# A change to a kernel

A Trainium2 kernel in raw Bass. Each change is traced through the code before it is run; then its result is given, and at the end why.

## The inputs

From the reference program:

~~~python
kernel_name = 'mk_conv_preact_d2_conv_nchw192_8ced0e'
~~~

The reference program's inputs, by name, type and shape:

~~~text
x: float32 [4, 192, 256, 256]
L0_conv_w_proj: float32 [192, 192]
L0_conv_fft_filter: float32 [192, 1, 1, 8, 5]
L1_conv_conv1_w: float32 [48, 192]
L1_conv_mag_s_w: float32 [16, 16, 3, 3]
L1_conv_mag_s_b: float32 [16]
L1_conv_mag_f_w: float32 [16, 16]
L1_conv_mag_f_b: float32 [16]
L1_conv_mag_w: float32 [16, 16]
L1_conv_mag_b: float32 [16]
L1_conv_pha_w: float32 [16, 16]
L1_conv_pha_b: float32 [16]
L1_conv_conv_0_w: float32 [16, 16]
L1_conv_conv_0_b: float32 [16]
L1_conv_conv_1_w: float32 [16, 16]
L1_conv_conv_1_b: float32 [16]
L1_conv_conv2_w: float32 [192, 48]
~~~

## The kernel

This version passes the check below. Parts that the changes do not touch are left out, as marked.

~~~python
import math
from contextlib import ExitStack
import numpy as np
import concourse.bass as bass
from concourse import mybir
ALU = mybir.AluOpType
ACT = mybir.ActivationFunctionType
F32 = mybir.dt.float32
U8 = mybir.dt.uint8
P = 128
NB, C, SIDE = 4, 192, 256
HC = C // 2
PATCH = 8
STRIPES = SIDE // PATCH
# ... lines 15 to 18 left out
C0 = 16
C1 = 48
BLK = 8
NFREQ = SIDE // 2 + 1
# ... lines 23 to 25 left out
def frft_matrix():
# ... lines 27 to 32 left out
    mid = slice(n_ - 1, 3 * n_ - 2)
# ... lines 34 to 49 left out
def patch_basis():
    y, x = np.meshgrid(np.arange(PATCH), np.arange(PATCH), indexing="ij")
    basis, taps = [], []
    for kx in range(PATCH // 2 + 1):
        for ky in range(PATCH):
# ... lines 55 to 63 left out
            basis.append(np.cos(phase) * norm)
            taps.append(tap)
            if not alone:
                basis.append(np.sin(phase) * norm)
                taps.append(tap)
# ... lines 69 to 71 left out
def constants():
# ... lines 73 to 87 left out
    band = lambda off: (u[:, None] == np.arange(BLK)[None, :] + off).astype(float)
    out = {
# ... lines 90 to 98 left out
        "c_rfft": two_rows(np.concatenate([cos[:, :NFREQ], -sin[:, :NFREQ]], 1)),
        "c_irfft": np.stack([back_re, back_im], 1),
        "c_rep": np.tile(np.eye(C0), (1, BLK)),
        "c_band": np.stack([band(-1), band(0), band(1),
                            (u[:, None] == BLK - 1) * (np.arange(BLK)[None, :] == 0) * 1.0,
                            (u[:, None] == 0) * (np.arange(BLK)[None, :] == BLK - 1) * 1.0], 1),
    }
    return {n: np.ascontiguousarray(v, dtype=np.float32) for n, v in out.items()}
class Core:
# ... lines 108 to 111 left out
    def sbuf(self, stack, name, shape, dtype=F32):
        self.tensors += 1
        return stack.enter_context(self.nc.sbuf_tensor(f"{name}_{self.tensors}", shape, dtype))
    def psum(self, stack, name, shape):
        self.tensors += 1
        return stack.enter_context(self.nc.psum_tensor(f"{name}_{self.tensors}", shape, F32))
# ... lines 118 to 121 left out
def bcast(ap, axis, n):
    shape = list(ap.shape)
    view = ap.unsqueeze(axis)
    return view.to_broadcast(shape[:axis] + [n] + shape[axis:])
# ... lines 126 to 130 left out
class InputNorm:
    def __init__(self, k, st):
# ... lines 133 to 137 left out
        self.pair = k.sbuf(st, "stat_pair", [P, 2])
# ... lines 139 to 158 left out
    def load(self, eng, loaded, m, j, slot):
        eng.wait_ge(self.chunk_done, m * STAT_CHUNKS + j + 1)
        eng.dma_start(self.ring[:, slot, :], self.xv[m, j]).then_inc(loaded[slot], 16)
    def wait_chunk(self, dve, loaded, before, j_half, slot):
        dve.wait_ge(loaded[slot], before * (STAT_CHUNKS // 2 * 16) + j_half * 16 + 16)
    def records(self, j, slot, first, last):
        for r in range(first, last):
# ... lines 166 to 180 left out
    def quarter_spread(self, dve, m):
        v = self.nc.vector
        dve.wait_ge(self.mm, m * 3 + 1)
        v.tensor_copy(self.pair[:, 0:1], self.ps_mean)
        self.link(dve, m, 2, v.tensor_tensor(self.dev[:, :], self.mv[:, 0:1], self.ps_mean, ALU.subtract))
        self.link(dve, m, 3, v.tensor_tensor(self.dev[:, :], self.dev[:, :], self.dev[:, :], ALU.mult))
        self.link(dve, m, AT_PAIR, v.tensor_tensor(self.pair[:, 1:2], self.dev[:, :], self.mv[:, 1:2], ALU.add))
    def pe_channels(self, pe, m):
        pe.wait_ge(self.chain, m * CHAIN + AT_PAIR)
        for h in range(2):
            ins = self.nc.tensor.matmul(self.ps_chan[:, h, :], self.avg_ch[:, h * HC:(h + 1) * HC],
                                        self.pair[:, :], start=True, stop=True)
# ... lines 193 to 220 left out
    def bias(self, dve, m):
        dve.wait_ge(self.mm, m * 3 + 3)
        for h in range(2):
            ins = self.nc.vector.tensor_scalar(self.k.bias0[:, h, bass.ds(m, 1)], self.ps_bias[:, h:h + 1],
                                               self.flat[:, h:h + 1], -1.0, ALU.mult, ALU.mult)
        self.link(dve, m, CHAIN, ins)
def first_statistics(k, norm):
    nc, d = k.nc, k.dram
    with ExitStack() as st:
# ... lines 230 to 237 left out
        with nc.Block() as block:
            @block.sync
            def _(sp):
                with sp.Fori(0, STAT_CHUNKS // 2) as j:
# ... lines 242 to 244 left out
            def _(dve):
                dve.sem_inc(norm.chunk_done, 2)
                with dve.Fori(0, STAT_CHUNKS // 2) as j:
# ... lines 248 to 260 left out
            def _(act):
                for dst, src in loads:
                    act.dma_start(dst, src).then_inc(consts, 16)
# ... lines 264 to 271 left out
def patch_filter(k, norm):
# ... lines 273 to 279 left out
    with ExitStack() as st:
# ... lines 281 to 297 left out
        with nc.Block() as block:
            @block.sync
            def _(sp):
                for slot in range(SLOTS):
                    sp.dma_start(xt[:, slot, :, :], xv[0, slot]).then_inc(loaded[slot], 16)
                def turn(n, i, load_n, load_i):
                    for slot in range(SLOTS):
                        sp.wait_ge(measured, n * GPI + i * BODY + slot * GPS + GPS)
                        sp.dma_start(x1v[n, i * SLOTS + slot], xt[:, slot, :, :]).then_inc(stored[slot], 16)
                        if load_n is not None:
# ... lines 308 to 310 left out
                with sp.Fori(0, NB - 1) as n:
                    with sp.Fori(0, LAST) as i:
                        turn(n, i, n, i + 1)
                    turn(n, LAST, n + 1, 0)
                with sp.Fori(0, LAST) as i:
# ... lines 316 to 320 left out
            def _(pool):
                with pool.Fori(1, NB) as m:
                    with pool.Fori(0, STAT_CHUNKS // 2) as j:
# ... lines 324 to 326 left out
            def _(pe):
# ... lines 328 to 358 left out
                def image(n, more):
# ... lines 360 to 363 left out
                    with pe.Fori(0, STRIPES // SLOTS - 1) as i:
# ... lines 365 to 382 left out
                with pe.Fori(0, NB - 1) as n:
# ... lines 384 to 386 left out
            def _(act):
# ... lines 388 to 395 left out
                def turn(n, i, tail, more):
                    for at in range(BODY):
# ... lines 398 to 402 left out
                        if q >= GPS // 2 and (more or not tail or slot < SLOTS - 1):
# ... lines 404 to 406 left out
                            for piece in (2 * q - GPS, 2 * q - GPS + 1):
                                to_tiles(to, piece)
# ... lines 409 to 414 left out
                with act.Fori(0, NB - 1) as n:
                    with act.Fori(0, LAST) as i:
                        turn(n, i, False, True)
                    turn(n, LAST, True, True)
                with act.Fori(0, LAST) as i:
# ... lines 420 to 422 left out
            def _(dve):
# ... lines 424 to 431 left out
                def add_x(n, g, at):
                    dve.wait_ge(o_made, n * GPI + g + 1 + O_MADE)
                    slot, q = at // GPS % SLOTS, at % GPS
                    for h in range(2):
                        part = xt[:, slot, h, :].rearrange("c (y x) -> c y x", y=PATCH)[:, :, q * COLS:(q + 1) * COLS]
                        ins = nc.vector.scalar_tensor_tensor(
                            out=part, in0=o_ps[:, h, :].rearrange("c (y x) -> c y x", y=PATCH),
                            scalar=k.bias0[:, h, bass.ds(n, 1)], in1=part, op0=ALU.add, op1=ALU.add)
# ... lines 440 to 447 left out
                def ahead(n, i, at):
                    if isinstance(i, int):
                        chunk, part = at // 2, at % 2
                        pieces = ((0, 3), (3, 6))[part]
                        if chunk >= SLOTS:
                            return
                    else:
                        chunk, part = at // GPS, at % GPS
                        pieces = ((0, 2), (2, 3), (3, 5), (5, 6))[part]
                    if part == 0:
                        norm.wait_chunk(dve, norm.loaded_ahead, n, i * (SLOTS // 2) + chunk // 2, chunk % 2)
                    norm.records(i * SLOTS + chunk, chunk % 2, *pieces)
                def image(n, more):
                    times_filter(n, 0, 0)
                    with dve.Fori(0, STRIPES // SLOTS - 1) as i:
# ... lines 463 to 489 left out
                with dve.Fori(0, NB - 1) as n:
# ... lines 491 to 495 left out
def mixing_weights(k):
    nc, d = k.nc, k.dram
    N_SMALL = TAPS + 3
    with ExitStack() as st:
# ... lines 500 to 502 left out
        first = k.sbuf(st, "conv1_first", [C0, C])
# ... lines 504 to 509 left out
        band = k.sbuf(st, "band", [P, 5, BLK])
# ... lines 511 to 536 left out
        loads = [(conv_s[:, :, :], d["mag_s_w"].rearrange("m c a b -> m c (a b)")),
                 (mag_t[:, :], d["mag_w_t"]), (mag_f[:, :], d["mag_f_w"]), (first[:, :], d["conv1_w"][0:C0, :]),
# ... lines 539 to 545 left out
        with nc.Block() as block:
            @block.sync
            def _(sp):
                for dst, src in loads:
                    sp.dma_start(dst, src).then_inc(consts, 16)
# ... lines 551 to 556 left out
            def _(dve):
# ... lines 558 to 604 left out
                def place(dst, small_index, band_index):
                    return v.tensor_tensor(dst.rearrange("p (u o) -> p u o", u=BLK),
                                           bcast(wide[:, small_index, :], 1, BLK),
                                           bcast(band[:, band_index, :], 2, C0), ALU.mult)
                for dy in range(3):
                    link(place(k.mix[:, IN_BLOCK + dy, :], dy * 3 + 1, 1))
                    for dx in (0, 2):
                        link(place(part[:, :], dy * 3 + dx, dx))
                        link(v.tensor_tensor(k.mix[:, IN_BLOCK + dy, :], k.mix[:, IN_BLOCK + dy, :], part[:, :],
                                             ALU.add))
                    link(place(k.mix[:, FROM_PREV + dy, :], dy * 3 + 0, 3))
                    link(place(k.mix[:, FROM_NEXT + dy, :], dy * 3 + 2, 4))
                for i in range(3):
                    link(place(k.mix[:, OUTER + i, :], TAPS + i, 1))
# ... lines 619 to 629 left out
            def _(pe):
# ... lines 631 to 640 left out
                for h in range(2):
                    ins = t.matmul(ps_w0[:, h, :], first[:, h * HC:(h + 1) * HC], conv0_t[:, :], start=True, stop=True)
# ... lines 643 to 661 left out
def give_credits(k):
    d = k.dram
    tables = ((k.frft, "c_frft"), (k.ifrft, "c_ifrft"), (k.dft, "c_dft"), (k.irfft, "c_irfft"), (k.eye, "c_eye"))
    with k.nc.Block() as block:
        @block.sync
        def _(sp):
            tabled = k.sem("tables_loaded")
            for table, name in tables:
                sp.dma_start(table[(slice(None),) * len(table.shape)], d[name]).then_inc(tabled, 16)
# ... lines 671 to 691 left out
def rows_and_output(k, rn, on):
    nc, d = k.nc, k.dram
    F, R = 2 * SIDE, 2 * NFREQ
# ... lines 695 to 697 left out
    with ExitStack() as st:
        if rn is not None:
# ... lines 700 to 704 left out
            r_sb = k.sbuf(st, "rows_r", [P, 2, R])
# ... lines 706 to 710 left out
            stage = [(f_sb, f_ps, F), (r_sb, r_ps, R), (i_sb, i_ps, SIDE)]
        if on is not None:
# ... lines 713 to 727 left out
        rows_v = [d[name].rearrange("n (s y) c f -> n s (y c) f", y=PATCH) for name in ("t_f", "t_r", "r_0")]
# ... lines 729 to 731 left out
        with nc.Block() as block:
            @block.sync
            def _(sp):
                if rn is not None:
                    sp.dma_start(rfft[:, :, :], d["c_rfft"]).then_inc(consts, 16)
                with sp.Fori(0, TURNS) as i:
                    for slot in range(SLOTS):
                        if rn is not None:
                            sp.wait_ge(conv_made, rn * STRIPES + i * SLOTS + slot + 1 - SLOTS + CONV_MADE)
                            sp.dma_start(xt[:, slot, :, :], x1v[rn, i * SLOTS + slot]).then_inc(loaded[slot], 16)
                        if on is not None:
# ... lines 743 to 753 left out
            def _(pe):
# ... lines 755 to 761 left out
                def conv1(i, slot, other=None):
# ... lines 763 to 765 left out
                    for y in range(PATCH):
# ... lines 767 to 773 left out
                        if other is not None and y < SUMS:
# ... lines 775 to 789 left out
                if rn is None:
                    with pe.Fori(0, TURNS) as i:
# ... lines 792 to 794 left out
                else:
                    pe.wait_ge(consts, rn * 16 + 16)
                    conv1(0, 0)
                    with pe.Fori(0, LAST) as i:
                        for slot in range(SLOTS):
                            conv1(i + (slot + 1) // SLOTS, (slot + 1) % SLOTS, None if on is None else (i, slot))
                            rows(i, slot)
                    for slot in range(SLOTS):
                        if slot + 1 < SLOTS:
                            conv1(LAST, slot + 1, None if on is None else (LAST, slot))
                        elif on is not None:
# ... lines 806 to 809 left out
            def _(dve):
# ... lines 811 to 826 left out
                if rn is None:
                    with dve.Fori(0, TURNS) as i:
                        for slot in range(SLOTS):
                            sums(i, slot)
                else:
                    move_conv1(0, 0)
                    with dve.Fori(0, LAST) as i:
                        for slot in range(SLOTS):
                            if on is not None:
                                sums(i, slot)
                            move_conv1(i + (slot + 1) // SLOTS, (slot + 1) % SLOTS)
                    for slot in range(SLOTS):
                        if on is not None:
# ... lines 840 to 843 left out
            def _(act):
                with act.Fori(0, TURNS) as i:
                    for slot in range(SLOTS):
                        if on is not None:
# ... lines 848 to 852 left out
                        if rn is not None:
                            s = rn * STRIPES + i * SLOTS + slot
                            act.wait_ge(rows_made, s + 1 + ROWS_MADE)
                            for b, (sb, ps, w) in enumerate(stage):
# ... lines 857 to 860 left out
                            for b, (sb, ps, w) in enumerate(stage):
                                act.dma_start(rows_v[b][rn, i * SLOTS + slot],
                                              sb[:, slot % 2, :]).then_inc(stored[b][slot % 2], 16)
                if rn is not None:
                    for b in range(3):
                        for slot in range(2):
                            act.wait_ge(stored[b][slot], rn * (8 * STRIPES) + 8 * STRIPES + STORED)
                if on is not None:
                    for slot in range(SLOTS):
                        act.wait_ge(o_stored[slot], on * (TURNS * 32) + TURNS * 32 + O_STORED)
                act.sem_inc(k.sem("r_in_dram"), 1)
N_F = 33
N_R = 17
F_RUNS = ((0, 5, 0), (5, 23, LO), (28, 4, HI), (32, 1, SIDE - BLK))
R_LAST = NFREQ - BLK
IN_LAST = HI - (LO + 22 * BLK)
OUT_LAST = LO - 4 * BLK
MAGIC = 1.5 * 2.0**23
TURN = 6.2831850
FRFT, DFT, IFRFT, IRFFT = range(4)
def paired(eng, first, count, body):
    if count > 2:
        with eng.Fori(0, count // 2) as i:
            for p in range(2):
                body(i * 2 + p, (first + p) % 2)
    else:
        for j in range(count // 2 * 2):
            body(j, (first + j) % 2)
    if count % 2:
        body(count - 1, (first + count - 1) % 2)
def spectra(k, n):
    nc, d = k.nc, k.dram
    COLS_A_F, COLS_A_R, COLS_C_F, COLS_C_R = 0, N_F, N_F + N_R, N_F + N_R + STRIPES
    N_COLS = N_F + N_R + 2 * STRIPES
    N_ROOT = N_F + N_R + STRIPES
# ... lines 896 to 902 stand in the diff
        mag = k.sbuf(st, "magnitude", [P, N_F, SIDE])
        half_tan = k.sbuf(st, "half_tangent", [P, N_F, SIDE])
        left = k.sbuf(st, "real_negative", [P, N_F, SIDE], U8)
        frft, ifrft, dft, irfft, eye = k.frft, k.ifrft, k.dft, k.irfft, k.eye
        quarter, ones = k.quarter, k.ones
        cols = k.sbuf(st, "cols", [P, 2, 2, 2, P])
        squares = k.sbuf(st, "squares", [P, 2, 2 * SIDE])
        angle = k.sbuf(st, "half_angle", [P, 2, SIDE])
        work = k.sbuf(st, "work", [P, SIDE])
        phase = k.sbuf(st, "phase", [P, 2, SIDE])
        mixed_mag = k.sbuf(st, "mixed_mag", [P, SIDE])
        turns = k.sbuf(st, "turns", [P, SIDE])
        whole = k.sbuf(st, "whole_turns", [P, SIDE])
        rest = k.sbuf(st, "rest", [P, 2, 2, SIDE])
        wave = k.sbuf(st, "wave", [P, 2, 2, SIDE])
        flat = wave
        flip = k.sbuf(st, "flipped", [P, 2, 2, 2, P])
        out_sb = k.sbuf(st, "out_rows", [P, 2, 2 * SIDE])
        cols_ps = k.psum(st, "ps_cols", [P, 2, 2 * SIDE])
        mix_ps = k.psum(st, "ps_mix", [P, 2, 2, SIDE])
        flip_ps = k.psum(st, "ps_flip", [P, 2, 2, P])
        back_ps = k.psum(st, "ps_back", [P, 2 * SIDE])
        S = lambda name: k.sem("c_" + name)
        plane_in = S("plane_in")
        staged, made, squared, added, rooted, freed, chain_a = (
            S(n) for n in ("staged", "made", "squared", "added", "rooted", "freed", "chain_a"))
        angled, phased, mixed, turned, waved, formed, flipped, spread, backed, rowed = (
            S(n) for n in ("angled", "phased", "mixed", "turned", "waved", "formed", "flipped", "spread",
                           "backed", "rowed"))
        chain_phase, chain_turn = S("chain_phase"), S("chain_turn")
        lifted, halved = S("lifted"), S("halved")
        sent = [S("sent0"), S("sent1")]
        nyquist_sent = S("nyquist_sent")
        MADE, FREED, LIFTED, HALVED, PHASED, MIXED, TURNED, WAVED, FLIPPED, BACKED, SPREAD, ROWED, FORMED, SENT = (
            CREDIT["c_" + s] for s in ("made", "freed", "lifted", "halved", "phased", "mixed", "turned", "waved", "flipped", "backed",
                                       "spread", "rowed", "formed", "sent0"))
        plane_f = lambda h: plane[:, h, :].rearrange("p (c r w) -> p r w c", c=C0, r=2)
        plane_back = lambda h: mag[:, 0:STRIPES, :].rearrange("p b x -> p (b x)").rearrange(
            "p (c r w) -> p r w c", c=C0, r=2)
        plane_r = lambda h: plane[:, h, 0:C0 * 2 * NFREQ].rearrange("p (c r w) -> p r w c", c=C0, r=2)
        flat_f = d["w_f"].rearrange("n u c f -> n (u c) f")
# ... lines 944 to 950 stand in the diff
        with nc.Block() as block:
            @block.sync
            def _(sp):
# ... lines 954 to 969 stand in the diff
                        store(22, 1, hi=IN_LAST * C0)
                    elif first == 28:
                        paired(sp, 28, 4, store)
                    else:
                        store(0, 0, lo=(HI + 4 * BLK - u0) * C0)
                def store_r(j, slot):
                    sp.wait_ge(rowed, n * N_MIX + N_F + j + 1 + ROWED)
                    sp.dma_start(flat_r[n, bass.ds(j * (BLK * C0), P), :], out_sb[:, slot, :]).then_inc(sent[slot], 16)
                sp.wait_ge(rowed, n * N_MIX + N_F + 1 + ROWED)
                sp.dma_start(flat_r[n, 0:P, 0:SIDE], out_sb[:, 1, 0:SIDE]).then_inc(sent[1], 16)
                sp.dma_start(flat_r[n, C0:P, SIDE:2 * SIDE], out_sb[C0:P, 1, SIDE:2 * SIDE]).then_inc(nyquist_sent, 16)
                paired(sp, N_F + 1, N_R - 2, lambda j, slot: store_r(j + 1, slot))
                sp.wait_ge(rowed, n * N_MIX + N_MIX + ROWED)
                sp.dma_start(flat_r[n, 0:C0, SIDE:2 * SIDE], out_sb[P - C0:P, 1, 0:SIDE]).then_inc(sent[1], 16)
                def store_c(j, slot):
# ... lines 985 to 1001 stand in the diff
                        src = source(h)[:, :, bass.ds(pos, BLK), :]
                        if h == 0:
                            ins = nc.gpsimd.tensor_tensor(dst, src, bcast(bcast(ones[:, :], 1, BLK), 1, 2), ALU.mult)
                        else:
# ... lines 1006 to 1012 stand in the diff
                paired(pool, COLS_C_R, STRIPES, lambda j, slot: stage(n, COLS_C_R + j, slot, plane_back, 1, j * BLK, 4))
            @block.tensor
            def _(pe):
                mm = nc.tensor.matmul
                wide = {FRFT: (frft, SIDE, 0), DFT: (dft, 3 * SIDE, 2 * SIDE), IFRFT: (ifrft, SIDE, 0)}
                def columns(n, number, slot, transform):
                    pe.wait_ge(staged, n * N_COLS + number + 1)
                    if transform in (FRFT, DFT):
                        pe.wait_ge(lifted, n * N_MIX + number - 1 + LIFTED)
                    else:
                        pe.wait_ge(freed, n * N_C + (number - N_MIX) - 1 + FREED)
                    if transform == IRFFT:
                        for ri in range(2):
                            ins = mm(cols_ps[:, slot, 0:SIDE], cols[:, slot, 0, ri, :], irfft[:, ri, :],
                                     start=(ri == 0), stop=(ri == 1))
                    else:
                        table, re, im = wide[transform]
                        for h in range(2):
                            for ri, at in enumerate((re, im)):
# ... lines 1032 to 1038 stand in the diff
                    if kind in ("first", "inner", "last"):
                        rows = IN_LAST * C0 if kind == "last" else P
                        terms = [(rows, IN_BLOCK, b)]
                        if kind != "first":
                            terms.append((P, FROM_PREV, b - 1))
                        if kind != "last":
# ... lines 1045 to 1050 stand in the diff
                        for lo, hi in ((0, LO), (HI, SIDE)):
                            mm(out(lo, hi), k.mix[:, OUTER, :], mag[:, b, lo:hi], start=True, stop=True)
# ... lines 1053 to 1062 stand in the diff
                        for ri in range(2):
# ... lines 1064 to 1069 stand in the diff
                        for ri, at in enumerate((re, im)):
                            ins = mm(back_ps[:, :], flip[:, slot, h, ri, :], table[:, h, at:at + 2 * SIDE],
                                     start=(h + ri == 0), stop=(h + ri == 2))
                    ins.then_inc(backed, 1)
# ... lines 1074 to 1080 stand in the diff
                step_f(5, 1, "first")
# ... lines 1082 to 1096 stand in the diff
                paired(pe, COLS_C_F, STRIPES, lambda j, slot: columns(n, COLS_C_F + j, slot, IFRFT))
                paired(pe, COLS_C_R, STRIPES, lambda j, slot: columns(n, COLS_C_R + j, slot, IRFFT))
            @block.scalar
            def _(act):
                a = nc.scalar.activation
                def root(n, number, slot, dst, out=None, j=None):
                    act.wait_ge(made, n * N_COLS + number + 1 + MADE)
                    if out is None:
                        act.wait_ge(halved, n * N_MIX + number - 1 + HALVED)
                    a(squares[:, slot, :], cols_ps[:, slot, :], ACT.Square).then_inc(squared, 1)
                    if out is None:
                        a(flat[:, slot, :, :], cols_ps[:, slot, :].rearrange("p (r x) -> p r x", r=2),
                          ACT.Copy).then_inc(lifted, 1)
                    else:
                        act.wait_ge(sent[slot], sent_before(n, out, j, slot))
                    act.wait_ge(added, n * N_ROOT + number + 1)
                    if out is None:
                        act.wait_ge(lifted, n * N_MIX + number + 1 + LIFTED)
                        a(squares[:, slot, SIDE:2 * SIDE], flat[:, slot, 0, :], ACT.Abs)
                    a(dst, squares[:, slot, 0:SIDE], ACT.Sqrt).then_inc(rooted, 1)
                def half_angle(n, b, slot, base):
                    act.wait_ge(phased, n * N_MIX + base + b - 1 + PHASED)
                    a(angle[:, slot, :], half_tan[:, b, :], ACT.Arctan).then_inc(angled, 1)
                def waves(n, b, slot):
                    act.wait_ge(turned, n * N_MIX + b + 1 + TURNED)
                    act.wait_ge(flipped, n * N_MIX + b - 1 + FLIPPED)
                    a(wave[:, slot, 0, :], rest[:, slot, 1, :], ACT.Sin, scale=-TURN, bias=quarter[:, :])
                    a(wave[:, slot, 1, :], rest[:, slot, 0, :], ACT.Sin, scale=TURN).then_inc(waved, 1)
                def move_flip(n, b, slot):
                    act.wait_ge(flipped, n * N_MIX + b + 1 + FLIPPED)
                    act.wait_ge(backed, n * N_MIX + b - 1 + BACKED)
                    a(flip[:, slot, :, :, :], flip_ps[:, :, :, :], ACT.Copy).then_inc(spread, 1)
                def move_back(n, base, j, slot, nyquist=False):
                    act.wait_ge(backed, n * N_MIX + base + j + 1 + BACKED)
                    act.wait_ge(sent[slot], sent_before(n, base, j, slot))
                    if nyquist:
                        act.wait_ge(nyquist_sent, n * 16 + 16)
                    a(out_sb[:, slot, :], back_ps[:, :], ACT.Copy).then_inc(rowed, 1)
                for first, count, u0 in F_RUNS:
                    paired(act, first, count,
                           lambda j, slot: root(n, first + j, slot, mag[:, first + j, :]))
                def turn_f(b, slot, ahead=True):
                    waves(n, b, slot)
                    move_back(n, 0, b - 1, 1 - slot)
# ... lines 1141 to 1147 stand in the diff
                half_angle(n, 2, 0, 0)
                move_flip(n, 0, 0)
                paired(act, 1, 30, lambda j, slot: turn_f(j + 1, slot))
                turn_f(31, 1, False)
                turn_f(32, 0, False)
# ... lines 1153 to 1162 stand in the diff
                    if ahead:
                        half_angle(n, j + 2, slot, N_F)
                    move_flip(n, N_F + j, slot)
                half_angle(n, 0, 1, N_F)
                half_angle(n, 1, 0, N_F)
                waves(n, N_F, 1)
# ... lines 1169 to 1175 stand in the diff
                move_back(n, N_F, 16, 1, nyquist=True)
                def root_back(j, slot):
                    root(n, COLS_C_F + j, slot, out_sb[:, slot, 0:SIDE], out=OUT_C_F, j=j)
                for j in range(2):
                    root_back(j, j)
                act.wait_ge(mixed, n * N_MIX + N_MIX + MIXED)
# ... lines 1182 to 1190 stand in the diff
                def add_squares(n, number, slot):
                    dve.wait_ge(squared, n * N_ROOT + number + 1)
                    v.tensor_tensor(squares[:, slot, 0:SIDE], squares[:, slot, 0:SIDE],
                                    squares[:, slot, SIDE:2 * SIDE], ALU.add).then_inc(added, 1)
                def negative(n, number, slot, b):
                    dve.wait_ge(lifted, n * N_MIX + number + 1 + LIFTED)
                    v.tensor_scalar(left[:, b, :], flat[:, slot, 0, :], 0.0, None, ALU.is_lt)
                def polar(n, number, slot, b, more=True):
                    dve.wait_ge(rooted, n * N_ROOT + number + 1)
                    dve.wait_ge(halved, n * N_MIX + number + HALVED)
                    link = n * (2 * N_MIX) + number * 2
                    v.scalar_tensor_tensor(out=work[:, :], in0=squares[:, slot, SIDE:2 * SIDE], scalar=1e-30,
                                           in1=mag[:, b, :], op0=ALU.max, op1=ALU.add).then_inc(chain_a, 1)
                    if more:
                        add_squares(n, number + 1, 1 - slot)
                    dve.wait_ge(chain_a, link + 1)
                    v.reciprocal(work[:, :], work[:, :]).then_inc(chain_a, 1)
                    if more:
                        negative(n, number + 1, 1 - slot, b + 1)
                    dve.wait_ge(chain_a, link + 2)
                    v.tensor_tensor(half_tan[:, b, :], flat[:, slot, 1, :], work[:, :],
                                    ALU.mult).then_inc(halved, 1)
                def polar_all(n, first, count):
                    add_squares(n, first, first % 2)
                    negative(n, first, first % 2, 0)
                    paired(dve, first, count - 1, lambda j, slot: polar(n, first + j, slot, j))
                    polar(n, first + count - 1, (first + count - 1) % 2, count - 1, more=False)
                def full_angle(n, b, slot, base):
                    dve.wait_ge(angled, n * N_MIX + base + b + 1)
                    dve.wait_ge(mixed, n * N_MIX + base + b - 1 + MIXED)
                    dve.wait_ge(phased, n * N_MIX + base + b + PHASED)
                    link = (n * N_MIX + base + b) * 3
# ... lines 1223 to 1231 left out
                    v.scalar_tensor_tensor(out=phase[:, slot, :], in0=angle[:, slot, :], scalar=2.0,
                                           in1=work[:, :], op0=ALU.mult, op1=ALU.add).then_inc(phased, 1)
                def turn_of(n, b, slot, row):
                    dve.wait_ge(mixed, n * N_MIX + b + 1 + MIXED)
                    dve.wait_ge(waved, n * N_MIX + b - 1 + WAVED)
                    dve.wait_ge(formed, n * N_MIX + b + FORMED)
                    link = (n * N_MIX + b) * 3
                    if row is None:
                        v.tensor_scalar(mixed_mag[:, :], mix_ps[:, slot, 0, :],
                                        k.mix_bias[:, B_FOURIER:B_FOURIER + 1], None, ALU.add)
                        shift = k.mix_bias[:, B_FOURIER_TURNS:B_FOURIER_TURNS + 1]
                    else:
                        v.tensor_tensor(mixed_mag[:, :], mix_ps[:, slot, 0, :], k.bias_row[:, row, :], ALU.add)
                        shift = k.mix_bias[:, B_ANGLE:B_ANGLE + 1]
                    v.tensor_scalar(turns[:, :], mix_ps[:, slot, 1, :], 1 / (2 * math.pi), shift, ALU.mult,
                                    ALU.add).then_inc(chain_turn, 1)
                    dve.wait_ge(chain_turn, link + 1)
                    v.tensor_scalar(whole[:, :], turns[:, :], MAGIC, MAGIC, ALU.add,
                                    ALU.subtract).then_inc(chain_turn, 1)
                    dve.wait_ge(chain_turn, link + 2)
                    v.tensor_tensor(rest[:, slot, 0, :], turns[:, :], whole[:, :],
                                    ALU.subtract).then_inc(chain_turn, 1)
                    dve.wait_ge(chain_turn, link + 3)
                    v.scalar_tensor_tensor(out=rest[:, slot, 1, :], in0=rest[:, slot, 0, :], scalar=-1.0,
                                           in1=rest[:, slot, 0, :], op0=ALU.mult, op1=ALU.max).then_inc(turned, 1)
                def form(n, b, slot):
                    dve.wait_ge(waved, n * N_MIX + b + 1 + WAVED)
                    v.tensor_tensor(wave[:, slot, :, :], wave[:, slot, :, :], bcast(mixed_mag[:, :], 1, 2),
                                    ALU.mult).then_inc(formed, 1)
                def turn(n, base, j, slot, row, ahead=True):
                    turn_of(n, base + j, slot, row)
                    form(n, base + j, slot)
# ... lines 1264 to 1269 stand in the diff
                paired(dve, 5, 23, lambda j, slot: turn(n, 0, j + 5, slot, 0))
                paired(dve, 28, 3, lambda j, slot: turn(n, 0, j + 28, slot, 1))
# ... lines 1272 to 1277 stand in the diff
                turn(n, N_F, 14, 1, None, ahead=True)
                turn(n, N_F, 15, 0, None, ahead=False)
                turn(n, N_F, 16, 1, None, ahead=False)
                def sum_squares(j, slot):
                    dve.wait_ge(squared, n * N_ROOT + COLS_C_F + j + 1)
                    v.tensor_tensor(squares[:, slot, 0:SIDE], squares[:, slot, 0:SIDE],
                                    squares[:, slot, SIDE:2 * SIDE], ALU.add).then_inc(added, 1)
# ... lines 1285 to 1295 stand in the diff
        k.mix2 = k.sbuf(k.stack, "mix_conv2", [2 * C1, 3, P])
        k.mix = k.sbuf(k.stack, "mix", [P, TAPS + 3, P])
        k.mix_bias = k.sbuf(k.stack, "mix_bias", [P, 5])
        k.bias_row = k.sbuf(k.stack, "bias_row", [P, 2, SIDE])
        k.w1 = k.sbuf(k.stack, "w_conv1", [HC, NB, 2, C1])
        k.conv1_row = k.sbuf(k.stack, "conv1_row", [P, NB, C1])
        k.quarter = k.sbuf(k.stack, "quarter_turn", [P, 1])
        k.ones = k.sbuf(k.stack, "ones_channels", [P, C0])
        with ExitStack() as first:
            k.basis = k.sbuf(first, "basis", [P, 2, P])
            k.avg_c = k.sbuf(first, "avg_group", [HC, HC])
            k.gain = k.sbuf(first, "gain", [P, C])
            k.w_proj = k.sbuf(first, "w_proj", [HC, NB, 2, C])
            k.bias0 = k.sbuf(first, "bias0", [HC, 2, NB])
            k.x1_recs = k.sbuf(first, "x1_recs", [HC, NB, 2, STRIPES, QUADS, 6])
            with ExitStack() as both:
                norm = InputNorm(k, both)
                first_statistics(k, norm)
                patch_filter(k, norm)
            mixing_weights(k)
        k.frft = k.sbuf(k.stack, "frft", [P, 2, 3 * SIDE])
        k.ifrft = k.sbuf(k.stack, "ifrft", [P, 2, 3 * SIDE])
        k.dft = k.sbuf(k.stack, "dft", [P, 2, 5 * SIDE])
        k.irfft = k.sbuf(k.stack, "irfft", [P, 2, SIDE])
        k.eye = k.sbuf(k.stack, "eye", [P, P])
        give_credits(k)
        rows_and_output(k, 0, None)
        with nc.Fori(0, NB - 1) as n:
            spectra(k, n)
            rows_and_output(k, n + 1, n)
        spectra(k, NB - 1)
# ... lines 1327 to 1339 left out
SCRATCH = {
    "x1": [NB, C, SIDE, SIDE],
    "t_f": [NB, SIDE, C0, 2 * SIDE], "t_r": [NB, SIDE, C0, 2 * NFREQ],
    "w_f": [NB, SIDE, C0, 2 * SIDE], "w_r": [NB, P, C0, 2 * SIDE],
    "r_0": [NB, SIDE, C0, SIDE], "r_f": [NB, SIDE, C0, SIDE], "r_r": [NB, SIDE, C0, SIDE],
}
def kernel(**inputs):
# ... lines 1347 to 1351 left out
    dram = {n: nc.dram_tensor(n, a.shape, mybir.dt.from_np(a.dtype), kind="ExternalInput").ap()
            for n, a in arrays.items()}
    for n, shape in SCRATCH.items():
        dram[n] = nc.dram_tensor(n, shape, F32).ap()
    dram["out"] = nc.dram_tensor("out", [NB, C, SIDE, SIDE], F32, kind="ExternalOutput").ap()
# ... lines 1357 to 1359 left out
~~~

## The check

Each version is built for the chip and then run in the instruction-level simulator with its race detector on. The run must end, and the outputs must be finite and agree with the reference within bounds. A version can fail by a data race, a semaphore race, a deadlock, NaN or inf, wrong values, a read of memory that it has not written, or a refusal by the build. The simulator fills memory that was never written with NaN and refuses most reads of bytes that still belong to an earlier tile. The race detector takes semaphore waits and drains, with what follows from them, as order. Queue order serves between TensorE's matmuls and transposes, except in the row-tile case below; on another engine it does not order a compute instruction's write after an earlier compute instruction's read, whatever the distance. It also counts as data races, when nothing orders them, two engines on one PSUM bank and 32-partition quadrant, reads included; two matmuls from different row tiles of one tiling mode into one bank and quadrant; and two Pool instructions in which different Q7 cores both read or both write the same 16 partitions, the cores being counted from each operand's start partition. A wait on an engine's compute instruction covers its earlier compute instructions. Most reads of SBUF or PSUM bytes last written under another tensor's name are refused, padding included.

## Change 1, to the kernel above

~~~diff
--- before.py
+++ after.py
@@ -896,7 +896,7 @@
     N_MIX = N_F + N_R
     N_C = 2 * STRIPES
     OUT_C_F, OUT_C_R = N_MIX, N_MIX + STRIPES
-    N_OUT = N_MIX + 2 * STRIPES
+    N_OUT = N_MIX + STRIPES + STRIPES // 2
     assert N_COLS % 2 == 0 and N_MIX % 2 == 0 and N_OUT % 2 == 0
     with ExitStack() as st:
         plane = k.sbuf(st, "plane", [P, 2, C0 * 2 * SIDE])
@@ -944,7 +944,16 @@
         flat_r = d["w_r"].rearrange("n u c f -> n (u c) f")
         rows_f = d["r_f"].rearrange("n y c x -> n (y c) x")
         rows_r = d["r_r"].rearrange("n y c x -> n (y c) x")
+        PIECES_T_R, PIECES_W_F, PIECES_W_R = 4, 8, 4
+        FIRST_W = 64
+        THERE = [32, 64]
+        for pieces in (PIECES_T_R, PIECES_W_F, PIECES_W_R):
+            THERE.append(THERE[-1] + 16 * pieces)
         half_rows = lambda name, n: d[name][n].rearrange("(h u) c f -> u h (c f)", h=2)
+        def load_piece(eng, dst, src, piece, pieces, width):
+            size = C0 // pieces * width
+            at = (slice(None),) * (len(src.shape) - 1) + (bass.ds(piece * size, size),)
+            eng.dma_start(dst[at], src[at]).then_inc(plane_in, 16)
         def sent_before(n, out, j, slot):
             p = (slot - out) % 2
             return n * (N_OUT // 2 * 16) + (j - p) * 8 + (out + p - slot) // 2 * 16 + SENT
@@ -954,16 +963,21 @@
                 def rows_out(n, out, j, slot, dst, lo=0, hi=P):
                     sp.dma_start(dst, out_sb[lo:hi, slot, 0:dst.shape[-1]]).then_inc(sent[slot], 16)
                 sp.wait_ge(made, n * N_COLS + MADE)
-                sp.dma_start(plane[:, :, :], half_rows("t_f", n)).then_inc(plane_in, 16)
+                for lo, hi in ((0, FIRST_W), (FIRST_W, SIDE)):
+                    for h in range(2):
+                        sp.dma_start(plane[:, h, :].rearrange("p (f w) -> p f w", w=SIDE)[:, :, lo:hi],
+                                     half_rows("t_f", n)[:, h].rearrange("p (f w) -> p f w", w=SIDE)[:, :, lo:hi]
+                                     ).then_inc(plane_in, 16)
                 sp.wait_ge(made, n * N_COLS + COLS_A_R + MADE)
-                sp.dma_start(plane[:, :, 0:C0 * 2 * NFREQ], half_rows("t_r", n)).then_inc(plane_in, 16)
                 for first, count, u0 in F_RUNS:
                     def store(j, slot, first=first, u0=u0, lo=0, hi=P):
                         b = first + j
                         sp.wait_ge(rowed, n * N_MIX + b + 1 + ROWED)
                         rows_out(n, b, 0, slot, flat_f[n, bass.ds((u0 + j * BLK) * C0 + lo, hi - lo), :], lo, hi)
                     if first == 0:
-                        paired(sp, 0, 4, store)
+                        for j in range(4):
+                            load_piece(sp, plane, half_rows("t_r", n), j, PIECES_T_R, 2 * NFREQ)
+                            store(j, j % 2)
                         store(4, 0, hi=OUT_LAST * C0)
                     elif first == 5:
                         paired(sp, 5, 22, store)
@@ -985,17 +999,18 @@
                     sp.wait_ge(rooted, n * N_ROOT + COLS_C_F + j + 1)
                     sp.dma_start(rows_f[n, bass.ds(j * P, P), :], out_sb[:, slot, 0:SIDE]).then_inc(sent[slot], 16)
                 paired(sp, OUT_C_F, STRIPES, store_c)
-                def store_cr(j, slot):
-                    sp.wait_ge(freed, n * N_C + STRIPES + j + 1 + FREED)
-                    sp.dma_start(rows_r[n, bass.ds(j * P, P), :], out_sb[:, slot, 0:SIDE]).then_inc(sent[slot], 16)
-                paired(sp, OUT_C_R, STRIPES, store_cr)
+                def store_cr(pair, slot):
+                    sp.wait_ge(freed, n * N_C + STRIPES + pair * 2 + 2 + FREED)
+                    sp.dma_start(rows_r[n, bass.ds(pair * (2 * P), 2 * P), :].rearrange("(b p) x -> p b x", b=2),
+                                 out_sb[:, slot, :].rearrange("p (b x) -> p b x", b=2)).then_inc(sent[slot], 16)
+                paired(sp, OUT_C_R, STRIPES // 2, store_cr)
                 for slot in range(2):
                     sp.wait_ge(sent[slot], n * (N_OUT // 2 * 16) + N_OUT // 2 * 16 + SENT)
                 sp.sem_inc(S("in_dram"), 1)
             @block.gpsimd
             def _(pool):
                 def stage(n, number, slot, source, halves, pos, planes):
-                    pool.wait_ge(plane_in, n * 64 + planes * 16)
+                    pool.wait_ge(plane_in, n * THERE[4] + THERE[planes])
                     pool.wait_ge(made, n * N_COLS + number - 1 + MADE)
                     for h in range(halves):
                         dst = cols[:, slot, h, :, :].rearrange("p r (u c) -> p r u c", c=C0)
@@ -1006,7 +1021,8 @@
                             ins = nc.gpsimd.tensor_copy(dst, src)
                     ins.then_inc(staged, 1)
                 for first, count, u0 in F_RUNS:
-                    paired(pool, first, count, lambda j, slot: stage(n, first + j, slot, plane_f, 2, u0 + j * BLK, 1))
+                    paired(pool, first, count, lambda j, slot: stage(n, first + j, slot, plane_f, 2, u0 + j * BLK,
+                                                                          0 if first == 0 else 1))
                 paired(pool, COLS_A_R, 16, lambda j, slot: stage(n, COLS_A_R + j, slot, plane_r, 2, j * BLK, 2))
                 stage(n, COLS_A_R + 16, 1, plane_r, 2, R_LAST, 2)
                 paired(pool, COLS_C_F, STRIPES, lambda j, slot: stage(n, COLS_C_F + j, slot, plane_f, 2, j * BLK, 3))
@@ -1032,7 +1048,7 @@
                                 ins = mm(cols_ps[:, slot, :], cols[:, slot, h, ri, :],
                                          table[:, h, at:at + 2 * SIDE], start=(h + ri == 0), stop=(h + ri == 2))
                     ins.then_inc(made, 1)
-                def mix(n, b, slot, kind, base=0):
+                def mix(n, b, slot, kind, base=0, between=None):
                     pe.wait_ge(phased, n * N_MIX + base + b + 1 + PHASED)
                     pe.wait_ge(turned, n * N_MIX + base + b - 1 + TURNED)
                     out = lambda lo, hi: mix_ps[:, slot, 0, lo:hi]
@@ -1045,6 +1061,8 @@
                             terms.append((P, FROM_NEXT, b + 1))
                         todo = [(r, w + dy, at, dy) for r, w, at in terms for dy in (1, 0, 2)]
                         for i, (r, w, at, dy) in enumerate(todo):
+                            if i == len(todo) // 2:
+                                between()
                             lo, hi = LO + (dy == 0), HI - (dy == 2)
                             mm(out(lo, hi), k.mix[0:r, w, :], mag[0:r, at, lo + dy - 1:hi + dy - 1],
                                start=(i == 0), stop=(i == len(todo) - 1))
@@ -1053,10 +1071,12 @@
                     else:
                         w = FOURIER if kind == "fourier" else OUTER
                         mm(out(0, SIDE), k.mix[:, w, :], mag[:, b, :], start=True, stop=True)
+                        if between is not None:
+                            between()
                     w = FOURIER if kind == "fourier" else ANGLE
                     mm(mix_ps[:, slot, 1, :], k.mix[:, w, :], phase[:, slot, :],
                        start=True, stop=True).then_inc(mixed, 1)
-                def back(n, b, slot, table, re, im):
+                def to_partitions(n, b, slot):
                     pe.wait_ge(formed, n * N_MIX + b + 1 + FORMED)
                     pe.wait_ge(spread, n * N_MIX + b + SPREAD)
                     for h in range(2):
@@ -1064,6 +1084,7 @@
                             ins = nc.tensor.transpose(flip_ps[:, h, ri, :], wave[:, slot, ri, h * P:(h + 1) * P],
                                                       eye[:, :])
                     ins.then_inc(flipped, 1)
+                def back(n, b, slot, table, re, im):
                     pe.wait_ge(spread, n * N_MIX + b + 1 + SPREAD)
                     pe.wait_ge(rowed, n * N_MIX + b + ROWED)
                     for h in range(2):
@@ -1074,7 +1095,7 @@
                 for first, count, u0 in F_RUNS:
                     paired(pe, first, count, lambda j, slot: columns(n, first + j, slot, FRFT))
                 def step_f(b, slot, kind):
-                    mix(n, b, slot, kind)
+                    mix(n, b, slot, kind, between=lambda: to_partitions(n, b - 1, 1 - slot))
                     back(n, b - 1, 1 - slot, ifrft, SIDE, 0)
                 mix(n, 0, 0, "outer")
                 paired(pe, 1, 4, lambda j, slot: step_f(j + 1, slot, "outer"))
@@ -1082,15 +1103,17 @@
                 paired(pe, 6, 21, lambda j, slot: step_f(j + 6, slot, "inner"))
                 step_f(27, 1, "last")
                 paired(pe, 28, 5, lambda j, slot: step_f(j + 28, slot, "outer"))
+                to_partitions(n, N_F - 1, 0)
                 back(n, N_F - 1, 0, ifrft, SIDE, 0)
                 paired(pe, COLS_A_R, 16, lambda j, slot: columns(n, COLS_A_R + j, slot, DFT))
                 columns(n, COLS_A_R + 16, 1, DFT)
                 mix(n, 0, 1, "fourier", base=N_F)
                 def step_r(j, slot):
-                    mix(n, j, slot, "fourier", base=N_F)
+                    mix(n, j, slot, "fourier", base=N_F, between=lambda: to_partitions(n, N_F + j - 1, 1 - slot))
                     back(n, N_F + j - 1, 1 - slot, dft, SIDE, 0)
                 paired(pe, N_F + 1, 15, lambda j, slot: step_r(j + 1, slot))
                 step_r(16, 1)
+                to_partitions(n, N_F + 16, 1)
                 back(n, N_F + 16, 1, dft, SIDE, 0)
                 pe.wait_ge(lifted, n * N_MIX + N_MIX + LIFTED)
                 pe.sem_inc(S("a_is_over"), 1)
@@ -1141,7 +1164,7 @@
                     if ahead:
                         half_angle(n, b + 2, slot, 0)
                     move_flip(n, b, slot)
-                act.wait_ge(halved, n * N_MIX + N_F + HALVED)
+                act.wait_ge(halved, n * N_MIX + 2 + HALVED)
                 half_angle(n, 0, 0, 0)
                 half_angle(n, 1, 1, 0)
                 waves(n, 0, 0)
@@ -1153,10 +1176,11 @@
                 move_back(n, 0, 32, 0)
                 paired(act, COLS_A_R, 16, lambda j, slot: root(n, COLS_A_R + j, slot, mag[:, j, :]))
                 root(n, COLS_A_R + 16, 1, mag[:, 16, :])
-                act.wait_ge(halved, n * N_MIX + N_MIX + HALVED)
+                act.wait_ge(halved, n * N_MIX + N_F + 2 + HALVED)
                 for slot in range(2):
                     act.wait_ge(sent[slot], n * (N_OUT // 2 * 16) + (N_F + 1 - slot) // 2 * 16 + SENT)
-                act.dma_start(plane[:, :, :], half_rows("w_f", n)).then_inc(plane_in, 16)
+                w_f_piece = lambda piece: load_piece(act, plane, half_rows("w_f", n), piece, PIECES_W_F, 2 * SIDE)
+                w_f_piece(0)
                 def turn_r(j, slot, ahead=True, nyquist=True):
                     waves(n, N_F + j, slot)
                     move_back(n, N_F, j - 1, 1 - slot, nyquist=nyquist)
@@ -1169,7 +1193,11 @@
                 half_angle(n, 2, 1, N_F)
                 move_flip(n, N_F, 1)
                 turn_r(1, 0, nyquist=False)
-                paired(act, N_F + 2, 12, lambda j, slot: turn_r(j + 2, slot))
+                w_f_piece(1)
+                with act.Fori(2, PIECES_W_F) as piece:
+                    turn_r(piece * 2 - 2, 1)
+                    w_f_piece(piece)
+                    turn_r(piece * 2 - 1, 0)
                 turn_r(14, 1, ahead=True)
                 turn_r(15, 0, ahead=False)
                 turn_r(16, 1, ahead=False)
@@ -1182,9 +1210,13 @@
                 for slot in range(2):
                     act.wait_ge(sent[slot], n * (N_OUT // 2 * 16) + N_MIX // 2 * 16 + SENT)
                 act.wait_ge(nyquist_sent, n * 16 + 16)
-                act.dma_start(mag[:, 0:STRIPES, :].rearrange("p b x -> p (b x)"),
-                              d["w_r"][n].rearrange("u c f -> u (c f)")).then_inc(plane_in, 16)
-                paired(act, COLS_C_F + 2, STRIPES - 2, lambda j, slot: root_back(j + 2, slot))
+                for piece in range(PIECES_W_R):
+                    load_piece(act, mag[:, 0:STRIPES, :].rearrange("p b x -> p (b x)"),
+                               d["w_r"][n].rearrange("u c f -> u (c f)"), piece, PIECES_W_R, 2 * SIDE)
+                    for j in range(2):
+                        root_back(2 + piece * 2 + j, j)
+                DONE = 2 + 2 * PIECES_W_R
+                paired(act, COLS_C_F + DONE, STRIPES - DONE, lambda j, slot: root_back(j + DONE, slot))
             @block.vector
             def _(dve):
                 v = nc.vector
@@ -1264,6 +1296,7 @@
                     if ahead:
                         full_angle(n, j + 2, slot, base)
                 polar_all(n, 0, N_F)
+                dve.wait_ge(halved, n * N_MIX + N_F + HALVED)
                 full_angle(n, 0, 0, 0)
                 full_angle(n, 1, 1, 0)
                 paired(dve, 0, 5, lambda j, slot: turn(n, 0, j, slot, 1))
@@ -1272,6 +1305,7 @@
                 turn(n, 0, 31, 1, 1, ahead=False)
                 turn(n, 0, 32, 0, 1, ahead=False)
                 polar_all(n, COLS_A_R, N_R)
+                dve.wait_ge(halved, n * N_MIX + N_MIX + HALVED)
                 full_angle(n, 0, 1, N_F)
                 full_angle(n, 1, 0, N_F)
                 paired(dve, N_F, 14, lambda j, slot: turn(n, N_F, j, slot, None))
@@ -1285,11 +1319,13 @@
                     dve.wait_ge(added, n * N_ROOT + COLS_C_F + j + 1)
                     dve.sem_inc(freed, 1)
                 paired(dve, COLS_C_F, STRIPES, sum_squares)
-                def move_row(j, slot):
-                    dve.wait_ge(made, n * N_COLS + COLS_C_R + j + 1 + MADE)
-                    dve.wait_ge(sent[slot], sent_before(n, OUT_C_R, j, slot))
-                    v.tensor_copy(out_sb[:, slot, 0:SIDE], cols_ps[:, slot, 0:SIDE]).then_inc(freed, 1)
-                paired(dve, COLS_C_R, STRIPES, move_row)
+                def move_rows(pair, slot):
+                    for p in range(2):
+                        dve.wait_ge(made, n * N_COLS + COLS_C_R + pair * 2 + p + 1 + MADE)
+                        if p == 0:
+                            dve.wait_ge(sent[slot], sent_before(n, OUT_C_R, pair, slot))
+                        v.tensor_copy(out_sb[:, slot, p * SIDE:(p + 1) * SIDE], cols_ps[:, p, 0:SIDE]).then_inc(freed, 1)
+                paired(dve, OUT_C_R, STRIPES // 2, move_rows)
 def build(nc, dram):
     k = Core(nc, dram)
     with k.stack:
~~~

### Trace

1. Hunks in order.
- `N_OUT` goes from 114 to 98.
- `THERE` and `load_piece` are added on `plane_in`.
- The t_f load becomes four DMAs on sp. The t_r load becomes four pieces placed between the first stores.
- `store_cr` writes two row blocks per DMA from `out_sb`.
- `stage` waits on `THERE[planes]`, with index 0 for the first run.
- `mix` takes `between`, and `to_partitions` is split out of `back` (`flip_ps`, `wave`).
- On act, the `halved` waits are lowered, w_f goes in eight pieces and w_r in four.
- On dve, two `halved` waits are added and `move_row` becomes `move_rows`.

2. Totals of `plane_in`. `THERE` starts [32, 64] and then adds 64, 128 and 64, giving [32, 64, 128, 256, 320]. The increments per image are 4·16, 4·16, 8·16 and 4·16, which is 320. The base `n * THERE[4]` matches.

3. Does the first part of t_f hold all that the first run reads? The run is (0, 5, 0), so the positions are 0, 8, 16, 24 and 32, and the highest column is 39. `FIRST_W` is 64. The view `(f w)` with w=256 agrees with `(c r w)`. By area the split is sound.

4. What does the wait at 32 prove? sp issues four DMAs back to back: (0:64, h=0), (0:64, h=1), (64:256, h=0), (64:256, h=1). Each has `.then_inc(plane_in, 16)`, and no wait stands between them. Pool's first stage at n=0 waits `plane_in >= 0 + 32` and then reads columns 0:8 of both halves. The Trainium skill's DMA page says that a DMA's increments come from up to 16 engines that finish independently. It adds that with two DMAs in flight on one semaphore, a wait can pass before the earlier one has landed. Here 64 increments may be pending at the wait for 32. For example, 12 from DMA 1, 12 from DMA 2, 4 from DMA 3 and 4 from DMA 4 reach 32 with both first parts incomplete. Different increments can meet the wait, and nothing before pool's read closes this. The other wait in front of it, `made >= number - 1 + MADE`, concerns `cols` only.

5. Do the other `plane_in` thresholds share this? The wait at 64 is the total of the four. t_r is issued after `made` reaches COLS_A_R, which implies staged F columns and so 64 reached; its reader waits for all 128. w_f is issued on act after the `root` calls of the R columns, whose `made` implies 128, and its reader waits for 256. w_r follows `root_back(0)`, whose column needed 256, and its reader waits for 320. Next image's t_f follows `made` of all columns. Only the 32 threshold is a partial sum over DMAs in flight.

6. Overwrites of `plane`. t_r pieces come after all F columns are made, so pool's reads are over. w_f pieces come after act saw `made` for COLS_A_R + 16, so pool's t_r reads are over. The w_f source rows are covered by the `sent` waits. The act loop `Fori(2, 8)` runs turn_r(2) to turn_r(13), slots 1 and 0, twelve turns as before. These hold.

7. Lowered `halved` waits. half_angle 0 and 1 read `half_tan` 0 and 1, covered by +2. half_angle(2) waits for `phased` of 1, made after dve's new wait for the full `halved` count. `waves` writes `wave`, which is also `flat`, after `turned`, again behind that dve wait. `work` is rewritten by full_angle after the same wait, so the polar reads are done. The removed order is replaced.

8. PE order. Take b=10 inner: three terms give nine matmuls, and at i=4 `to_partitions(9)` waits formed 10 and spread 9. form(9) needs waved 10, and waves(9) needs turned of 9, which needs mixed of 9, already issued. move_flip(8) needs flipped of 8 and backed of 7, both earlier. No cycle appears. "first" and "last" have two terms, six matmuls and `between` at i=3. The call mix(n, 0, 0, "outer") has None and is guarded. The transposes go to `flip_ps`, one 2 KiB bank apart from `mix_ps`, so the open accumulation keeps its written-bits. The final `to_partitions` calls (32 slot 0, 16 slot 1) precede their `back`.

9. Output rows. OUT_C_R is 82. sent_before for pair 0 slot 0 gives 41·16, which is 25 + 16 stores. The last pair 15 on slot 1 gives p=1, 14·8 = 7·16 more, 48·16, then the end wait is 49·16. `store_cr` waits freed for pair·2+2, so both copies are done. `cols_ps[:, p]` matches since COLS_C_R is 82, even. DRAM rows for 16 pairs are 4096. This agrees.

10. w_r pieces go into `mag` after `mixed` reaches N_MIX, and the root_back calls 2 to 9, then 10 to 31 write `out_sb` only. Slots alternate from 0. Nothing new there.

11. Weighing. Everything but step 4 closes. The wait for 32 is met first, at image 0, before any new output. It may be met by increments of the wrong DMAs on a schedule that the hardware allows. The kernel elsewhere keeps a separate `nyquist_sent` for a second DMA in flight, which fits the danger. Data staleness would be a consequence; the fault itself is the ambiguous wait, so a semaphore race is the likeliest report. Some doubt remains over whether the detector takes DMAs of one queue as ordered in completion, in which case the version would pass.

Verdict before the run: it fails with a semaphore race (chance of passing: 20 in 100).

### Result

The version failed with a semaphore race.

~~~text
SemaphoreRace: Pool (I-14437) waits for semaphore $176 c_plane_in >= 32, which can be met by SP (I-5662) (incremented it to 16), SP (I-5667) (incremented it to 32) and also by SP (I-5672) (incremented it to 48), SP (I-5677) (incremented it to 64): on hardware the wait may pass after either.
~~~

## Trying a fix

Step 4 found this: Pool's wait for 32 on `c_plane_in` is meant for the column 0:64 loads I-5662 and I-5667, but I-5672 and I-5677, the column 64:256 loads, may supply it. Step 5 clears the other thresholds. SP must hold the later pair back.

~~~diff
--- before.py
+++ after.py
@@ -965,4 +965,6 @@
                 sp.wait_ge(made, n * N_COLS + MADE)
                 for lo, hi in ((0, FIRST_W), (FIRST_W, SIDE)):
+                    if lo > 0:
+                        sp.wait_ge(plane_in, n * THERE[4] + THERE[0])
                     for h in range(2):
                         sp.dma_start(plane[:, h, :].rearrange("p (f w) -> p f w", w=SIDE)[:, :, lo:hi],
~~~

SP now issues the column 64:256 loads only after both first parts have added their 32, so their increments come after those that Pool's wait counts. The totals 64 to 320 stay as they are. No deadlock is in sight, since the first two loads depend on nothing behind the new wait. The remaining risk is a second fault, hidden so far because this wait stood at the start of image 0, among the split transposes or paired output rows. Chance of passing: 83 in 100.

The patched version passed the check.

The run confirms that holding SP until `plane_in` has the first 32 clears the race, and that no second fault shows; the patched version was not run on a chip. The patch cures the fault: later increments now follow those that Pool counts. It gives up the overlap between the two pairs of t_f loads. A separate semaphore for the pair at `lo == 0` would keep it. No run tested the other hunks alone.

## Why change 1 failed

Rule: a threshold below the total of the DMAs in flight on one semaphore does not say which of them landed, unless the increments that it does not count are ordered after the wait or after the increments that it counts. The Trainium skill's DMA page states its cause: engines finish independently, and two DMAs sharing a semaphore can fill each other's count. Before the change there was one t_f DMA of 16, waited for in full, and later loads were issued only after progress that implied the earlier wait.

A chip could be harmed: Pool could copy columns of `plane` that have not landed. That is not run.

The trace in hindsight. The trace's verdict was right, and steps 4 and 5 decided it. One detail of step 10 is false: the `root_back` calls do not write `out_sb` only, since `root` also writes `squares[:, slot, :]` by its Square. They still do not write `mag`, so its conclusion stands. Read as block numbers, `phased` of 1 in step 7 and `backed` of 7 in step 8 are each one too high: `half_angle` for block 2 waits for `phased` of block 0, and `move_flip` for block 8 waits for `backed` of block 6. Both conclusions stand.

Recounted and agreeing: [32, 64, 128, 256, 320], highest column 39, 41·16, 48·16, 49·16, and `between` at i=4 of nine matmuls or i=3 of six.

The first result settles the doubt in step 11: the detector does not take the increments of these DMAs of one queue on one semaphore as ordered at Pool's wait. The patched version keeps the loosened `halved` waits, the moved transposes and the paired row stores, so the check accepts them together. The credit values stand on left-out lines; steps 7 and 8 used only counts relative to them.

To carry over. When one load is split into several DMAs on the same semaphore, list every increment that may be in flight at each wait. A threshold below that total does not identify the DMAs that have landed, even when one queue issued them in order, unless the increments left uncounted are ordered after the wait or, as in the patch, after the counted ones.
